# A change to a kernel

A Trainium2 kernel in Tile for eight cores. Each change is traced through the code before it is run; then its result is given, and at the end why.

## The inputs

From the reference program:

~~~python
kernel_name = 'mk_prb_d1_jaxref_r4_87a0d9'
~~~

The reference program's inputs, by name, type and shape, before any split over the cores:

~~~text
L0_attn_x: bfloat16 [2, 2048, 256]
L0_attn_Wq: bfloat16 [256, 256]
L0_attn_bq: bfloat16 [256]
L0_attn_Wk: bfloat16 [256, 256]
L0_attn_bk: bfloat16 [256]
L0_attn_Wv: bfloat16 [256, 256]
L0_attn_bv: bfloat16 [256]
L0_attn_Wo: bfloat16 [256, 256]
L0_attn_bo: bfloat16 [256]
L0_attn_relative_k: bfloat16 [511, 16]
L0_attn_relative_v: bfloat16 [511, 16]
L0_ffn_router_w: bfloat16 [8, 256]
L0_ffn_gate_w: bfloat16 [8, 256, 512]
L0_ffn_gate_b: bfloat16 [8, 512]
L0_ffn_up_w: bfloat16 [8, 256, 512]
L0_ffn_up_b: bfloat16 [8, 512]
L0_ffn_down_w: bfloat16 [8, 512, 256]
L0_ffn_down_b: bfloat16 [8, 256]
~~~

## The kernel

This version passes the check below. Parts that the changes do not touch are left out, as marked.

~~~python
import numpy as np
import concourse.bass as bass
from concourse import mybir
BF = mybir.dt.bfloat16
F32 = mybir.dt.float32
I32 = mybir.dt.int32
ALU = mybir.AluOpType
ACT = mybir.ActivationFunctionType
AX = mybir.AxisListType
ENG = mybir.EngineType
NB = 16
NCH = 8
UMIN = -796
TW = 1308
WMIN = -831
A1W = 768
NW1 = 448
NW2 = 708
EXT = 1535
SUM_LO, SUM_HI = 1e-25, 1e25
def input_shard_spec():
    return {"L0_attn_x": ("core_a", None, None)}
def band_kind(c, rb):
    lo, hi = 256 * c, 256 * c + 255
    if rb * 128 - hi > 255:
        return 1
    if rb * 128 + 127 - lo < -766:
        return -1
    return 0
def consts():
# ... lines 31 to 47 left out
    for q in range(128):
        k, h2 = q % 32, (q // 32) % 2
        for kind in range(3):
            if k < 16 or (kind == 0 and k == 16) or (kind == 2 and k == 18):
                mk[q, kind, h2] = 1.0
    parts.append(mk.reshape(128, 6))
    m32 = np.zeros((128, 2))
    for q in range(128):
        for a in range(2):
            if q % 32 < 16 or q % 32 == 16 + 2 * a:
                m32[q, a] = 1.0
    parts.append(m32)
    m8 = np.zeros((128, 8))
    for q in range(128):
        m8[q, q // 16] = 1.0
    parts.append(m8)
    parts.append(np.ones((128, 1)))
    er = np.zeros((128, 2, 4))
    for a in range(2):
        for j in range(4):
            er[32 * j + 16 + 2 * a, a, j] = 1.0
    parts.append(er.reshape(128, 8))
    sc = np.zeros((128, 4))
    for j in range(4):
        sc[32 * j + 16, j] = 1.0
    parts.append(sc)
    mj = np.zeros((128, 4))
    for q in range(128):
        if q % 32 < 16:
            mj[q, q // 32] = 1.0
    parts.append(mj)
    return np.concatenate(parts, axis=1).astype(np.float32)
def kernel(tc, ins, outs):
    nc = tc.nc
# ... lines 82 to 85 left out
    CT = nc.inline_tensor(consts(), name="consts_tab")
    per_cm = tc.sbuf_pool(name="per", bufs=1)
    per = per_cm.__enter__()
    work_cm = tc.sbuf_pool(name="work", bufs=2)
    work = work_cm.__enter__()
    dram_cm = tc.tile_pool(name="dram", bufs=1, space=bass.MemoryType.DRAM)
    dram = dram_cm.__enter__()
    w_cm = tc.sbuf_pool(name="wts", bufs=2)
    wpool = w_cm.__enter__()
    pp_cm = tc.sbuf_pool(name="pp", bufs=4)
    ppool = pp_cm.__enter__()
    mid_cm = tc.sbuf_pool(name="mid", bufs=1)
    mid = mid_cm.__enter__()
    pro_cm = tc.sbuf_pool(name="pro", bufs=1)
    pro = pro_cm.__enter__()
    ps_s_cm = tc.psum_pool(name="ps_s", bufs=2)
    ps_s = ps_s_cm.__enter__()
    ps_v_cm = tc.psum_pool(name="ps_v", bufs=1)
    ps_v = ps_v_cm.__enter__()
    ps_m_cm = tc.psum_pool(name="ps_m", bufs=1)
    ps_m = ps_m_cm.__enter__()
    wsb = {}
    for nme in ("Wq", "Wk", "Wv", "Wo"):
        wsb[nme] = (mid if nme == "Wo" else pro).tile([128, 2, 256], BF, name="w_" + nme)
    xb = pro.tile([128, NB, 256], BF, name="xb")
    def load_w(nme, eng=None):
        (eng or nc.sync).dma_start(out=wsb[nme][:], in_=ins["L0_attn_" + nme].rearrange("(o p) d -> p o d", p=128))
    def load_x(g, eng):
        eng.dma_start(out=xb[:, 4 * g:4 * g + 4], in_=x[0, 512 * g:512 * g + 512].rearrange("(b p) d -> p b d", p=128))
    G4 = (2, 3, 1, 0)
    cf = per.tile([128, 361], F32, name="cf")
    nc.scalar.dma_start(out=cf[:], in_=CT[:, :])
    load_w("Wq")
    load_x(2, nc.scalar)
    q64 = (nc.sync.partition_id() % 4) * 64
    xo = per.tile([128, 4, 256], BF, name="xo")
    for ch in range(2):
        src = x[0].rearrange("(t c r) d -> c r t d", t=4, c=2, r=256)[ch]
        nc.sync.dma_start(out=xo[64 * ch:64 * ch + 64], in_=src[bass.ds(q64, 64)])
    rel8 = pro.tile([8, 2, 16], BF, name="rel8")
    rel2 = pro.tile([2, 16], BF, name="rel2")
    for a, t in ((0, 0), (1, 510)):
        nc.scalar.dma_start(out=rel8[:, a], in_=relk[t:t + 1].to_broadcast([8, 16]))
        nc.scalar.dma_start(out=rel2[a:a + 1], in_=relk[t:t + 1])
    bkk = pro.tile([4, 4, 16], BF, name="bkk")
    nc.scalar.dma_start(out=bkk[:], in_=ins["L0_attn_bk"].rearrange("(t h k) -> t h k", t=4, h=4))
    bq44 = pro.tile([4, 4, 16], BF, name="bq44")
    nc.scalar.dma_start(out=bq44[:], in_=ins["L0_attn_bq"].rearrange("(t h k) -> t h k", t=4, h=4))
    load_w("Wk")
    load_w("Wv")
    load_x(3, nc.sync)
    load_x(1, nc.sync)
    bv3 = pro.tile([128, 256], BF, name="bv3")
    nc.sync.dma_start(out=bv3[:], in_=ins["L0_attn_bv"][:].unsqueeze(0).to_broadcast([128, 256]))
    rv2 = per.tile([128, 2, 16], BF, name="rv2")
# ... lines 141 to 143 left out
    rk_sb = pro.tile([128, 4, 16], BF, name="rk_sb")
    nc.sync.dma_start(out=rk_sb[:, 0:3], in_=relk[0:384].rearrange("(t p) k -> p t k", p=128))
    nc.sync.dma_start(out=rk_sb[0:127, 3], in_=relk[384:511])
    bq16 = pro.tile([16, 16], BF, name="bq16")
    nc.sync.dma_start(out=bq16[:], in_=ins["L0_attn_bq"].rearrange("(h k) -> h k", h=16))
    gub = pro.tile([32, 2, 128], BF, name="gub")
# ... lines 150 to 152 left out
    def load_expert(e):
        gw = wpool.tile([128, 2, 512], BF, name="gw")
        uw = wpool.tile([128, 2, 512], BF, name="uw")
        dw = wpool.tile([128, 4, 256], BF, name="dw")
        nc.sync.dma_start(out=gw[:], in_=ins["L0_ffn_gate_w"][e].rearrange("(k p) f -> p k f", p=128))
        nc.sync.dma_start(out=uw[:], in_=ins["L0_ffn_up_w"][e].rearrange("(k p) f -> p k f", p=128))
        nc.sync.dma_start(out=dw[:], in_=ins["L0_ffn_down_w"][e].rearrange("(k p) f -> p k f", p=128))
        experts[e] = (gw, uw, dw)
    ext_v = dram.tile([EXT, 16], BF, name="ext_v")
# ... lines 162 to 166 left out
    def load_A(dst, w0, n):
        base = evf[bass.ds((192 + w0 - q64) * 16, n * 16)]
        src = bass.AP(base.tensor, base.offset, [[16, 128], [1, n * 16]], runtime_checks=base.runtime_checks, dep_tracking_offset=base.dep_tracking_offset)
        nc.sync.dma_start(out=dst, in_=src)
    A1 = per.tile([128, NW1 * 16], BF, name="A1")
# ... lines 172 to 175 left out
    dbo = mid.tile([9, 256], BF, name="dbo")
    nc.sync.dma_start(out=dbo[0:8], in_=ins["L0_ffn_down_b"][:, :])
    nc.sync.dma_start(out=dbo[8:9], in_=ins["L0_attn_bo"][:].unsqueeze(0))
    rw = mid.tile([8, 256], BF, name="rw")
    nc.sync.dma_start(out=rw[:], in_=ins["L0_ffn_router_w"][:, :])
    pro_man = tc.manual_schedule(engines={ENG.PE, ENG.Activation, ENG.DVE, ENG.Pool})
    pro_man.__enter__()
    eps = per.tile([128, 1], F32, name="eps")
    nc.vector.memset(eps[:], -0.5)
    warm = pro.tile([128, 1], F32, name="warm")
    nc.scalar.activation(warm[:], eps[:], ACT.Exp)
    wqP = pro.tile([128, 2, 16, 32], BF, name="wqP")
    wkP = pro.tile([128, 2, 16, 32], BF, name="wkP")
    wqR = mid.tile([128, 2, 16, 2, 16], BF, name="wqR")
    wvT = pro.tile([128, 2, 256], BF, name="wvT")
    nc.gpsimd.memset(wqP[:], 0.0)
    nc.gpsimd.memset(wkP[:], 0.0)
    bkd = pro.tile([4, 4, 32], F32, name="bkd")
    nc.vector.memset(bkd[:], 4.0)
    bqf = pro.tile([4, 4, 32], F32, name="bqf")
    nc.vector.memset(bqf[:], 0.0)
    pf = mid.tile([128, 4, 9], F32, name="pf")
    nc.vector.memset(pf[:], 1.0)
    cb = per.tile([128, 361], BF, name="cb")
    nc.vector.tensor_copy(cb[:], cf[:])
    identf = cf[:, 0:128]
    ident = cb[:, 0:128]
    ssel = cb[:, 256:320].rearrange("p (j m) -> p j m", j=2)
    mr = cb[:, 320:324]
    mq = cb[:, 324:328]
    m32 = cf[:, 334:336]
    m8 = cf[:, 336:344]
    onesf = cf[:, 344:345]
    selc = cf[:, 353:357]
    mj = cf[:, 357:361]
    Kb = per.tile([128, 4, 2048], BF, name="Kb")
    Vb = per.tile([128, NB, 288], BF, name="Vb")
    Vl = per.tile([128, 8, 288], BF, name="Vl")
    Vh = per.tile([128, 12, 288], BF, name="Vh")
    def vones(vt):
        nc.gpsimd.memset(vt[:, :, 16:272:17], 1.0)
        nc.gpsimd.memset(vt[:, :, 272:288], 1.0)
    def vview(vt, k):
        return vt[:, k, 0:272].rearrange("p (h k) -> p h k", h=16)[:, :, 0:16]
    vones(Vb)
    rot = [0]
    def misc(shape, dt=F32):
        return ps_m.tile(shape, dt, name="m")
    def psum(shape, dt=F32):
        rot[0] += 1
        k = rot[0] % 4
        return misc(shape, dt) if k == 3 else ps_v.tile(shape, dt, name=("av", "ar0", "ar1")[k])
    def ln_stats(src, key):
        mv = pro.tile([128, 4, 2], F32, name="mv", bufs=5)
        st = pro.tile([128, 4, 6], F32, name="bnst", bufs=2)
        for j in range(4):
            nc.vector.bn_stats(st[:, j], src[:, j])
        for j in range(4):
            nc.vector.bn_aggr(mv[:, j], st[:, j])
        ve = pro.tile([128, 4], F32, name="ve", bufs=5)
        nc.vector.tensor_scalar_add(ve[:], mv[:, :, 1], 1e-5)
        rs = (mid if key == "o" else pro).tile([128, 4], F32, name="rs" + key)
        nc.gpsimd.tensor_tensor(rs[:], ve[:], eps[:].to_broadcast([128, 4]), op=ALU.pow)
        return mv, rs
    def ln_shift(mv, rs, key):
        nm = (mid if key == "o" else pro).tile([128, 4], F32, name="nm" + key)
        nc.vector.scalar_tensor_tensor(nm[:], mv[:, :, 0], -1.0, rs[:], ALU.mult, ALU.mult)
        return nm
    def ln_apply(dst, src, mv, rs, nm):
        for j in range(4):
            if j % 2:
                nc.scalar.activation(dst[:, j], src[:, j], ACT.Identity, bias=nm[:, j:j + 1], scale=rs[:, j:j + 1])
            else:
                nc.vector.tensor_scalar(dst[:, j], src[:, j], mv[:, j, 0:1], rs[:, j:j + 1], ALU.subtract, ALU.mult)
    def to_cols(dst, src):
        pt = psum([128, 2, 512], BF)
        for kt in range(2):
            for j in range(4):
                nc.tensor.transpose(pt[:, kt, 128 * j:128 * j + 128], src[:, j, 128 * kt:128 * kt + 128], ident)
        return pt
    def wT(nme):
        pt = psum([128, 2, 256], BF)
        for o in range(2):
            for kt in range(2):
                nc.tensor.transpose(pt[:, kt, 128 * o:128 * o + 128], wsb[nme][:, o, 128 * kt:128 * kt + 128], ident)
        return pt
    pt = wT("Wq")
    v = pt[:].rearrange("p a (h k) -> p (a h) k", h=16)
    nc.scalar.copy(wqP[:].rearrange("p a h k -> p (a h) k")[:, :, 0:16], v)
    stats = {2: ln_stats(xb[:, 8:12], "2")}
    stats["o"] = ln_stats(xo, "o")
    rp = pro.tile([2, 8, 16], BF, name="rp")
# ... lines 268 to 270 left out
    bqr4 = pro.tile([4, 4, 2, 16], F32, name="bqr4")
    nc.vector.tensor_tensor(bqr4[:], bq44[:].unsqueeze(2).to_broadcast([4, 4, 2, 16]), rel8[0:4].unsqueeze(1).to_broadcast([4, 4, 2, 16]), op=ALU.mult)
    bqs4 = pro.tile([4, 4, 2], F32, name="bqs4")
# ... lines 274 to 277 left out
    rcol = pro.tile([128, 2], F32, name="rcol")
    nc.vector.tensor_copy(rcol[:], ptb[:])
    Rsel = pro.tile([128, 8, 2], BF, name="Rsel")
# ... lines 281 to 284 left out
    kbias = per.tile([128, 4], F32, name="kbias")
    nc.vector.tensor_scalar_mul(kbias[:], ptf[:, 0:4], 0.25)
    qbias = per.tile([128, 4], F32, name="qbias")
    nc.vector.tensor_copy(qbias[:], ptf[:, 4:8])
    pr = psum([128, 2, 16, 2])
    for kt in range(2):
        for o in range(2):
            nc.tensor.matmul(pr[:, kt, 8 * o:8 * o + 8], wsb["Wq"][:, o, 128 * kt:128 * kt + 128], Rsel[:], start=True, stop=True)
    nc.scalar.copy(wqP[:].rearrange("p a h k -> p (a h) k")[:, :, 16:20:2], pr[:].rearrange("p a h v -> p (a h) v"))
    xn_o = pro.tile([128, 4, 256], BF, name="xn_o")
    xnT = per.tile([128, 2, 512], BF, name="xnT")
    nmo = ln_shift(*stats["o"], "o")
    ln_apply(xn_o, xo, *stats["o"], nmo)
    pto = to_cols(xnT, xn_o)
    nc.vector.tensor_copy(xnT[:, 0], pto[:, 0])
    nc.scalar.copy(xnT[:, 1], pto[:, 1])
    pt = wT("Wk")
    nc.scalar.copy(wkP[:].rearrange("p a h k -> p (a h) k")[:, :, 0:16], pt[:].rearrange("p a (h k) -> p (a h) k", h=16))
    xns, xbts = {}, {}
    def grp_norm(g):
        xn = pro.tile([128, 4, 256], BF, name="xn", bufs=2)
        nm = ln_shift(*stats[g], str(g))
        ln_apply(xn, xb[:, 4 * g:4 * g + 4], *stats[g], nm)
        xbT = pro.tile([128, 2, 512], BF, name="xbT", bufs=2)
        pt = to_cols(xbT, xn)
        nc.vector.tensor_copy(xbT[:], pt[:])
        xbts[g] = xbT
    bvl = bv3[:].rearrange("p (h k) -> p h k", h=16)
    rvb = [rv2[:, a].unsqueeze(1).to_broadcast([128, 16, 16]) for a in range(2)]
    def grp_k(g, tp):
        cs = slice(512 * g, 512 * g + 512)
        pk = ps_s.tile([128, 2, 512], F32, name="s")
        for i in range(2):
            tt = 2 * tp + i
            for kt in range(2):
                nc.tensor.matmul(pk[:, i], wkP[:, kt, 4 * tt:4 * tt + 4, :].rearrange("p h k -> p (h k)"), xbts[g][:, kt], start=kt == 0, stop=kt == 1)
        for i in range(2):
            tt = 2 * tp + i
            nc.scalar.activation(Kb[:, tt, cs], pk[:, i], ACT.Identity, bias=kbias[:, tt:tt + 1], scale=0.25)
    def grp_v(g, jp):
        pv = psum([128, 2, 256])
        for i in range(2):
            j = 2 * jp + i
            for kt in range(2):
                nc.tensor.matmul(pv[:, i], xbts[g][:, kt, 128 * j:128 * j + 128], wvT[:, kt], start=kt == 0, stop=kt == 1)
        for i in range(2):
            rb = 4 * g + 2 * jp + i
            nc.vector.tensor_tensor(vview(Vb, rb), pv[:, i].rearrange("p (h k) -> p h k", h=16), bvl, op=ALU.add)
        for i in range(2):
            rb = 4 * g + 2 * jp + i
            if rb >= 4:
                nc.gpsimd.tensor_tensor(vview(Vh, rb - 4), vview(Vb, rb), rvb[1], op=ALU.add)
    Qf = per.tile([128, 2, 4, 512], BF, name="Qf")
    Qall = pro.tile([128, 4, 512], BF, name="Qall")
    def own_q(hb):
        pq = psum([128, 512])
        for kt in range(2):
            nc.tensor.matmul(pq[:], wqP[:, kt, 4 * hb:4 * hb + 4].rearrange("p h k -> p (h k)"), xnT[:, kt], start=kt == 0, stop=kt == 1)
        if hb % 2:
            nc.vector.tensor_scalar_add(Qall[:, hb], pq[:], qbias[:, hb:hb + 1])
        else:
            nc.scalar.activation(Qall[:, hb], pq[:], ACT.Identity, bias=qbias[:, hb:hb + 1])
    vones(Vh)
    stats[3] = ln_stats(xb[:, 12:16], "3")
    grp_norm(2)
    own_q(0)
    own_q(1)
    pt = wT("Wv")
    nc.scalar.copy(wvT[:], pt[:])
    own_q(2)
    own_q(3)
    grp_k(2, 0)
    grp_k(2, 1)
    grp_norm(3)
    stats[1] = ln_stats(xb[:, 4:8], "1")
    grp_v(2, 0)
    grp_v(2, 1)
    grp_k(3, 0)
    grp_norm(1)
    stats[0] = ln_stats(xb[:, 0:4], "0")
    grp_k(3, 1)
    nc.vector.tensor_scalar_mul(Qf[:, 1], Qall[:], m32[:, 1:2])
    grp_v(3, 0)
    grp_v(3, 1)
    grp_norm(0)
    nc.vector.tensor_scalar_mul(Qf[:, 0], Qall[:], m32[:, 0:1])
    pt = psum([16, 512], BF)
    for t in range(4):
        n = 128 if t < 3 else 127
        nc.tensor.transpose(pt[:, 128 * t:128 * t + n], rk_sb[0:n, t], ident[0:n, 0:n])
    extT = pro.tile([16, EXT + 1], BF, name="extT")
    nc.vector.tensor_copy(extT[:, 257:768], pt[:, 0:511])
    nc.vector.tensor_copy(extT[:, 768:1279], pt[:, 0:511])
    nc.vector.tensor_copy(extT[:, 0:257], pt[:, 0:1].to_broadcast([16, 257]))
    nc.vector.tensor_copy(extT[:, 1279:1536], pt[:, 510:511].to_broadcast([16, 257]))
    ext_k = dram.tile([16, EXT + 1], BF, name="ext_k")
    nc.sync.dma_start(out=ext_k[:], in_=extT[:])
    T = per.tile([128, TW], BF, name="T")
    for hf in range(2):
        for i in range(4):
            r0 = 64 * hf + 16 * i
            nc.sync.dma_start(out=T[r0:r0 + 16, :], in_=ext_k[:, bass.ds(227 - 32 * hf - i - q64, TW)])
    grp_k(1, 0)
    grp_k(1, 1)
    grp_v(1, 0)
    grp_v(1, 1)
    grp_k(0, 0)
    grp_k(0, 1)
    grp_v(0, 0)
    grp_v(0, 1)
    bq4 = pro.tile([16, 8, 16], F32, name="bq4")
    nc.vector.tensor_copy(bq4[:], bq16[:].unsqueeze(1).to_broadcast([16, 8, 16]))
    pt = psum([128, 16])
    nc.tensor.transpose(pt[:], bq4[:].rearrange("h r k -> h (r k)"), identf[0:16, 0:16])
    bias = per.tile([128, 16], F32, name="bias")
    nc.vector.tensor_copy(bias[:], pt[:])
    pt = psum([128, 64], BF)
    for a in range(2):
        nc.tensor.transpose(pt[:, 32 * a:32 * a + 32], gub[:, a], ident[0:32, 0:32])
    gu = per.tile([128, 64], F32, name="gu")
    nc.vector.tensor_copy(gu[:], pt[:])
    gbh = per.tile([128, 32], F32, name="gbh")
    nc.vector.tensor_scalar_mul(gbh[:], gu[:, 0:32], 0.5)
    pt = wT("Wq")
    v = pt[:].rearrange("p a (h k) -> p (a h) k", h=16)
    nc.vector.tensor_copy(wqR[:].rearrange("p a h r k -> p (a h) r k"), v.unsqueeze(2).to_broadcast([128, 32, 2, 16]))
    Qk = per.tile([128, 4, 8, 2, 4, 32], BF, name="Qk")
    for j in range(4):
        for hb in range(4):
            nc.vector.tensor_scalar_mul(Qk[:, hb, :, :, j, :].rearrange("p c f l -> p (c f) l"), Qall[:, hb].rearrange("p (a l) -> p a l", l=32), mj[:, j:j + 1])
    E = per.tile([128, 8, 128], BF, name="E")
    nc.gpsimd.tensor_copy(E[:], cf[:, 345:353].unsqueeze(2).to_broadcast([128, 8, 128]))
    pro_man.__exit__(None, None, None)
    Qb = per.tile([128, 8, 8, 16, 4], BF, name="Qb")
    def qb_head(h):
        pq = misc([128, 8, 8, 2])
        for kt in range(2):
            for hf in range(2):
                for j in range(2):
                    rhs = xnT[:, kt].rearrange("p (c f g j i) -> p c f g j i", c=8, f=2, g=8, j=2)[:, :, hf, :, j, :]
                    r0 = 64 * hf + 32 * j
                    nc.tensor.matmul(pq[r0:r0 + 32], wqR[:, kt, h].rearrange("p r k -> p (r k)"), rhs, start=kt == 0, stop=kt == 1)
        for j in range(2):
            nc.vector.scalar_tensor_tensor(
                Qb[:, :, :, h, 2 * j:2 * j + 2].rearrange("p c g i -> p (c g) i"), pq[:].rearrange("p c g i -> p (c g) i"), bias[:, h:h + 1],
                mq[:, 2 * j:2 * j + 2].unsqueeze(1).to_broadcast([128, 64, 2]), ALU.add, ALU.mult)
    vones(Vl)
    for rb in range(8):
        nc.gpsimd.tensor_tensor(vview(Vl, rb), vview(Vb, rb), rvb[0], op=ALU.add)
    pro_cm.__exit__(None, None, None)
    late_cm = tc.sbuf_pool(name="late", bufs=1, reuse_waits="tile")
    late = late_cm.__enter__()
    A2 = late.tile([128, NW2 * 16], BF, name="A2")
    load_A(A2[:], 0, NW2)
    yat = late.tile([128, 4, 256], F32, name="yat")
    yo = late.tile([128, 1026], BF, name="yo")
    nc.vector.memset(yo[:, 1024:1026], 0.0)
    rng = late.tile([128, 4, 2], F32, name="rng")
    pw = per.tile([128, 4, 8], F32, name="pw")
    y = per.tile([128, 4, 256], F32, name="y")
    mvo, rso = stats["o"]
    xnf = yat
    for t in range(4):
        nc.gpsimd.tensor_scalar(xnf[:, t], xo[:, t], rso[:, t:t + 1], nmo[:, t:t + 1], ALU.mult, ALU.add)
    xnTf = mid.tile([128, 2, 512], F32, name="xnTf")
    rwf = mid.tile([8, 256], F32, name="rwf")
    nc.vector.tensor_copy(rwf[:], rw[:])
    dbf = mid.tile([9, 256], F32, name="dbf")
    nc.vector.tensor_copy(dbf[:], dbo[:])
    rwT = mid.tile([128, 2, 8], F32, name="rwT")
    lgT = mid.tile([8, 512], F32, name="lgT")
    pfT = mid.tile([9, 4, 128], F32, name="pfT")
    def router_x(kt):
        pt = misc([128, 512])
        for t in range(4):
            nc.tensor.transpose(pt[:, 128 * t:128 * t + 128], xnf[:, t, 128 * kt:128 * kt + 128], identf)
        nc.vector.tensor_copy(xnTf[:, kt], pt[:])
    def router_w():
        pt = misc([128, 2, 8])
        for kt in range(2):
            nc.tensor.transpose(pt[:, kt], rwf[:, 128 * kt:128 * kt + 128], identf[0:8, 0:8])
        nc.vector.tensor_copy(rwT[:], pt[:])
    def router_l():
        pt = misc([8, 512])
        for kt in range(2):
            nc.tensor.matmul(pt[:], rwT[:, kt], xnTf[:, kt], start=kt == 0, stop=kt == 1)
        nc.vector.tensor_copy(lgT[:], pt[:])
    def router_p():
        lg = mid.tile([128, 4, 8], F32, name="lg")
        pt = misc([128, 4, 8])
        for t in range(4):
            nc.tensor.transpose(pt[:, t], lgT[:, 128 * t:128 * t + 128], identf[0:8, 0:8])
        nc.vector.tensor_copy(lg[:], pt[:])
        top = mid.tile([128, 4, 8], F32, name="top")
        for t in range(4):
            nc.vector.max(top[:, t], lg[:, t])
        ex = mid.tile([128, 4, 8], F32, name="ex")
        nc.vector.tensor_tensor(ex[:], lg[:], top[:, :, 0:1].to_broadcast([128, 4, 8]), op=ALU.subtract)
        nc.scalar.activation(ex[:], ex[:], ACT.Exp)
        mk = mid.tile([128, 4, 8], F32, name="mk")
        nc.vector.tensor_tensor(mk[:], lg[:], top[:, :, 1:2].to_broadcast([128, 4, 8]), op=ALU.is_ge)
        z = mid.tile([128, 4, 2], F32, name="z")
        nc.vector.reduce_sum(z[:, :, 0:1], ex[:], axis=AX.X)
        nc.vector.tensor_tensor(ex[:], ex[:], mk[:], op=ALU.mult)
        nc.vector.reduce_sum(z[:, :, 1:2], ex[:], axis=AX.X)
        den = mid.tile([128, 4, 1], F32, name="den")
        nc.vector.scalar_tensor_tensor(den[:], z[:, :, 0:1], 1e-9, z[:, :, 1:2], ALU.mult, ALU.add)
        nc.vector.reciprocal(den[:], den[:])
        nc.vector.tensor_tensor(pf[:, :, 0:8], ex[:], den[:].to_broadcast([128, 4, 8]), op=ALU.mult)
        nc.vector.tensor_scalar_mul(pw[:], pf[:, :, 0:8], 0.5)
    def router_t():
        pt = misc([9, 4, 128])
        for t in range(4):
            nc.tensor.transpose(pt[:, t], pf[:, t], identf)
        nc.vector.tensor_copy(pfT[:], pt[:])
    def router_y(tp):
        pt = misc([128, 2, 256])
        for i in range(2):
            t = 2 * tp + i
            nc.tensor.matmul(pt[:, i], pfT[:, t], dbf[:], start=True, stop=True)
        for i in range(2):
            t = 2 * tp + i
            nc.vector.tensor_tensor(y[:, t], pt[:, i], xo[:, t], op=ALU.add)
    woc = yo[:, 0:1024].rearrange("p (o h k) -> p o h k", o=2, h=16)
    nc.gpsimd.memset(woc, 0.0)
    nc.gpsimd.tensor_copy(woc.rearrange("p o h k -> p (o h) k")[:, :, 0:16], wsb["Wo"][:].rearrange("p o (h k) -> p (o h) k", h=16))
    woP = per.tile([128, 4, 256], BF, name="woP")
    def wo_t():
        pt = misc([128, 4, 256], BF)
        for hb in range(4):
            for o in range(2):
                nc.tensor.transpose(pt[:, hb, 128 * o:128 * o + 128], woc[:, o, 4 * hb:4 * hb + 4, :].rearrange("p h k -> p (h k)"), ident)
        nc.vector.tensor_copy(woP[:], pt[:])
    hts = {}
    def ffn_up(e, f, pm, t0, n):
        gw, uw, _ = experts[e]
        if f == 0 and t0 == 0:
            hts[e] = work.tile([128, 4, 512], BF, name="hT", bufs=2)
# ... lines 523 to 528 left out
        gv = work.tile([128, 2, 256], BF, name="gv", bufs=2)
        nc.vector.tensor_copy(gv[:], pg[:])
        th = work.tile([128, 256], BF, name="th", bufs=3)
        nc.scalar.activation(th[:], gv[:, 0], ACT.Tanh, bias=gbh[:, j:j + 1], scale=0.5)
        nc.vector.tensor_scalar_add(gv[:, 1], gv[:, 1], gu[:, 32 + j:33 + j])
        a1 = work.tile([128, 256], BF, name="a1", bufs=4)
        nc.vector.scalar_tensor_tensor(a1[:], gv[:, 0], gu[:, j:j + 1], gv[:, 1], ALU.add, ALU.mult)
        nc.vector.tensor_scalar_add(th[:], th[:], 1.0)
        nc.gpsimd.tensor_tensor(hT[:, f, t0:t0 + n], th[:], a1[:], op=ALU.mult)
    def ffn_down(e, tp, pm):
        dw = experts[e][2]
        hT = hts[e]
        pd = pm([128, 2, 256])
        for i in range(2):
            t = 2 * tp + i
            for f in range(4):
                nc.tensor.matmul(pd[:, i], hT[:, f, 128 * t:128 * t + 128], dw[:, f], start=f == 0, stop=f == 3)
        for i in range(2):
            t = 2 * tp + i
            nc.vector.scalar_tensor_tensor(y[:, t], pd[:, i], pw[:, t, e:e + 1], y[:, t], ALU.mult, ALU.add)
    def ffn_quanta(e, pm, n):
        return [lambda f=f, t0=t0: ffn_up(e, f, pm, t0, n) for t0 in range(0, 512, n) for f in range(4)] + [lambda tp=tp: ffn_down(e, tp, pm) for tp in range(2)]
    def far(cc, rb):
        ks = [band_kind(2 * cc + a, rb) for a in range(2)]
        return ks[0] if ks[0] == ks[1] else 0
    def scores_band(c, rb):
        kind = band_kind(c, rb)
        s = ps_s.tile([128, 2, 16, 32], F32, name="s")
        sf = s[:].rearrange("p f h l -> p f (h l)")
        for hb in range(4):
            for hf in range(2):
                nc.tensor.matmul(sf[:, hf, 128 * hb:128 * hb + 128], Kb[:, hb, 128 * rb:128 * rb + 128], Qk[:, hb, c, hf].rearrange("p j l -> p (j l)"),
                                 start=hb == 0, stop=False, skip_group_check=True)
        if kind == 0:
            for g in range(8):
                u = 128 * rb - 256 * c - 4 * g - UMIN
                for hf in range(2):
                    nc.tensor.matmul(
                        s[:, hf, :, 4 * g:4 * g + 4], T[64 * hf:64 * hf + 64, u:u + 128],
                        Qb[64 * hf:64 * hf + 64, c, g].rearrange("p h i -> p (h i)"),
                        start=False, stop=g == 7, skip_group_check=True)
        else:
            a = (kind + 1) // 2
            for j in range(4):
                for hf in range(2):
                    nc.tensor.matmul(s[:, hf, j:16:4, :], E[:, 4 * a + j, :], Qf[:, a, :, 64 * c + 32 * hf:64 * c + 32 * hf + 32],
                                     start=False, stop=j == 3, skip_group_check=True)
        return s
    def scores_far(cc, rb, jp):
        a = 0 if far(cc, rb) < 0 else 1
        s = ps_s.tile([128, 2, 4, 128], F32, name="s")
        for hb in range(4):
            for j2 in range(2):
                r0 = 32 * (2 * jp + j2)
                nc.tensor.matmul(s[:, j2, hb], Kb[r0:r0 + 32, hb, 128 * rb:128 * rb + 128], Qf[r0:r0 + 32, a, hb, 128 * cc:128 * cc + 128],
                                 start=hb == 0, stop=hb == 3, skip_group_check=True, tile_position=(r0, 0))
        return s
    def flat(ap):
        return ap.rearrange("p a b c -> p (a b c)")
    def step_scores(cc, rb, use):
        for i in range(2):
            use(i, scores_far(cc, rb, i) if far(cc, rb) else scores_band(2 * cc + i, rb))
    def step_exp(cc, rb, mid=None):
        P = ppool.tile([128, 2, 1024], BF, name="P")
        def use(i, s):
            nc.scalar.activation(P[:, i], flat(s[:]), ACT.Exp)
            if i == 0 and mid:
                mid()
        step_scores(cc, rb, use)
        return P
    def alloc_acc():
        return ps_v.tile([128, 512], F32, name="av"), [ps_v.tile([128, 512], F32, name="ar%d" % i) for i in range(2)]
    def order(cc):
        f = [rb for rb in range(NB) if far(cc, rb)]
        b = [rb for rb in range(NB) if not far(cc, rb)]
        if cc == 0:
            return [8, 9, 10, 11, 12, 13, 14, 15, 0, 6, 1, 7, 2, 3, 4, 5]
        o = []
        while f or b:
            if b:
                o.append(b.pop(0))
            if f and len(f) * 2 >= len(b):
                o.append(f.pop(0))
        return o
    orders = [order(cc) for cc in range(4)]
# ... lines 614 to 645 left out
    def finish_steps(cc, acc):
        av, ar = acc
        st = {}
        o2 = work.tile([128, 2, 8, 16, 4], BF, name="o2", bufs=1)
        for i in range(2):
            nc.vector.tensor_tensor(o2[:, i].rearrange("p g h i -> p (g h) i"), ar[i][:].rearrange("p (a i) -> p a i", i=4), mr.unsqueeze(1).to_broadcast([128, 128, 4]), op=ALU.mult)
        def fin2():
            avv = av[:].rearrange("p (b i f g l) -> p b i f g l", b=4, i=2, f=2, g=8)
            for ct in range(4):
                for hf in range(2):
                    for i in range(2):
                        o = o2[:, i].rearrange("p g (b c) l -> p b c g l", c=4)[:, :, ct]
                        nc.tensor.matmul(avv[32 * ct:32 * ct + 32, :, i, hf], ssel[:, hf], o, start=False, stop=True, skip_group_check=True)
            avs = work.tile([128, 512], F32, name="avs", bufs=1)
            nc.vector.tensor_scalar(avs[:], av[:], 3e38, -3e38, ALU.min, ALU.max)
            st["avs"] = avs
        def fin3():
            pt = misc([128, 4, 4])
            for hb in range(4):
                nc.tensor.matmul(pt[:, hb], st["avs"][:, 128 * hb:128 * hb + 128], selc, start=True, stop=True)
            rc = work.tile([128, 16], F32, name="rc", bufs=1)
            nc.vector.reciprocal(rc[:], pt[:].rearrange("p b c -> p (b c)"))
            rx = work.tile([128, 16, 32], F32, name="rx", bufs=1)
            nc.vector.tensor_copy(rx[:], rc[:].unsqueeze(2).to_broadcast([128, 16, 32]))
            nc.vector.reduce_max(rng[:, cc, 0:1], rc[:], axis=AX.X)
            nc.vector.tensor_reduce(rng[:, cc, 1:2], rc[:], axis=AX.X, op=ALU.min)
            st["rx"] = rx
        def fin3b():
            pb = misc([128, 512])
            for hb in range(4):
                nc.tensor.matmul(pb[:, 128 * hb:128 * hb + 128], st["rx"][:, 4 * hb:4 * hb + 4].rearrange("p c k -> p (c k)"), identf, start=True, stop=True)
            st["at"] = work.tile([128, 4, 128], BF, name="at", bufs=1)
            nc.vector.tensor_tensor(st["at"][:].rearrange("p b l -> p (b l)"), st["avs"][:], pb[:], op=ALU.mult)
        def fin4():
            py = misc([128, 256])
            for hb in range(4):
                nc.tensor.matmul(py[:], st["at"][:, hb], woP[:, hb], start=hb == 0, stop=hb == 3)
            nc.vector.tensor_copy(yat[:, cc], py[:])
        return [fin2, fin3, fin3b, fin4]
    mrow = dram.tile([NCH, 1024], BF, name="mrow")
    def redo(cc):
        mxt = ppool.tile([128, 2, 1024], BF, name="P")
        mx = mxt[:].rearrange("p i (f h l) -> p i f h l", f=2, h=16)
        for rb in range(NB):
            def upd(i, s):
                if far(cc, rb):
                    for j2 in range(2):
                        for k in range(2):
                            for hf in range(2):
                                d = mx[:, k, hf, 2 * i + j2:16:4, :]
                                v = s[:, j2, :, 64 * k + 32 * hf:64 * k + 32 * hf + 32]
                                if rb == 0:
                                    nc.vector.tensor_copy(d, v)
                                else:
                                    nc.vector.tensor_tensor(d, v, d, op=ALU.max)
                else:
                    d, v = flat(mx[:, i]), flat(s[:])
                    if rb == 0:
                        nc.vector.tensor_copy(d, v)
                    else:
                        nc.vector.tensor_tensor(d, v, d, op=ALU.max)
            step_scores(cc, rb, upd)
        for k in range(2):
            c = 2 * cc + k
            m8t = work.tile([128, 8], F32, name="m8t", bufs=1)
            pt = misc([128, 1024], BF)
            mf = flat(mx[:, k])
            for b in range(8):
                nc.tensor.transpose(pt[:, 128 * b:128 * b + 128], mf[:, 128 * b:128 * b + 128], ident)
            nc.vector.reduce_max(m8t[:], pt[:].rearrange("p (k r) -> p k r", k=8), axis=AX.X)
            mn = work.tile([128, 8], BF, name="mn", bufs=1)
            nc.vector.tensor_scalar_mul(mn[:], m8t[:], -1.0)
            nc.sync.dma_start(out=mrow[c].rearrange("(b p) -> p b", p=128), in_=mn[:])
            srcf = mrow[c:c + 1].rearrange("o (f b j l) -> o f b j l", f=2, b=4, j=4)
            for j in range(4):
                for hf in range(2):
                    nc.sync.dma_start(out=Qk[32 * j + 17:32 * j + 18, :, c, hf, j, :], in_=srcf[:, hf, :, j, :])
                    for a in range(2):
                        nc.sync.dma_start(out=Qf[32 * j + 17:32 * j + 18, a, :, 64 * c + 32 * hf:64 * c + 32 * hf + 32], in_=srcf[:, hf, :, j, :])
        acc = alloc_acc()
        for rb in orders[cc]:
            step_pv(cc, rb, step_exp(cc, rb), acc)
        for stp in finish_steps(cc, acc):
            stp()
    def send(t):
        src = yo[:, 256 * t:256 * t + 258]
        every = late.tile([128, 8, 258], BF, name="every", bufs=2)
        with tc.collective(replica_groups=[list(range(8))], shared_outs=[every[:]], sems=1) as cl:
            (recv,) = cl.sems
            cl.remote_dma_broadcast_einops(every[:], src, remote_sem=recv, repeat="R p f -> S p R f")
            cl.wait_inc(recv, 16, acquire=[every[:]])
        return every
    ov = out[:, :, :].rearrange("b (t c q r) d -> b t c r q d", t=4, c=2, q=4)
    def store(every, t, engs):
        k = 0
        for ch in range(2):
            for b in range(2):
                engs[k % len(engs)].dma_start(out=ov[b, t, ch], in_=every[64 * ch:64 * ch + 64, 4 * b:4 * b + 4, 0:256])
                k += 1
    def combine(ts):
        for t in ts:
            nc.vector.tensor_tensor(yo[:, 256 * t:256 * t + 256], y[:, t], yat[:, t], op=ALU.add)
    def check_range():
        mm = work.tile([128, 2], F32, name="mm")
        nc.vector.reduce_max(mm[:, 0:1], rng[:, :, 0], axis=AX.X)
        nc.vector.tensor_reduce(mm[:, 1:2], rng[:, :, 1], axis=AX.X, op=ALU.min)
        ok = work.tile([128, 1], F32, name="ok")
        nc.vector.tensor_scalar(ok[:], mm[:, 0:1], 1.0 / SUM_LO, None, ALU.is_le)
        nc.vector.scalar_tensor_tensor(yo[:, 1024:1025], mm[:, 1:2], 1.0 / SUM_HI, ok[:], ALU.is_ge, ALU.mult)
    def guard(every):
        okc = work.tile([128, 1], F32, name="okc")
        nc.vector.tensor_reduce(okc[:], every[:, :, 256], axis=AX.X, op=ALU.min)
        pc = misc([1, 1])
        nc.tensor.matmul(pc[:], okc[:], onesf, start=True, stop=True)
        cnt = work.tile([1, 1], I32, name="cnt")
        nc.vector.tensor_copy(cnt[:], pc[:])
        rv = nc.values_load(cnt[0:1, 0:1], min_val=0, max_val=128)
        with tc.If(rv < 128):
            for cc in range(4):
                redo(cc)
            for t in range(4):
                combine([t])
                store(send(t), t, [nc.sync])
    fillers = []
    for e in range(8):
        qs = ffn_quanta(e, misc, 256)
        if e >= 1 and e < 7:
            fillers += [lambda e=e, q0=qs[0]: (load_expert(e + 1), q0())] + qs[1:]
        else:
            fillers += qs
    nfill = len(fillers)
    todo = []
    pvq = []
    accs = {}
    man_cm = tc.manual_schedule(engines={ENG.PE, ENG.Activation})
    man_cm.__enter__()
    def drain_pv(keep, most):
        while len(pvq) > keep and most > 0 and not (todo and todo[0].__name__ == "fin2"):
            cc, rb, P = pvq.pop(0)
            if rb == orders[cc][0]:
                accs[cc] = alloc_acc()
            step_pv(cc, rb, P, accs[cc])
            most -= 1
            if rb == orders[cc][-1]:
                todo.extend(finish_steps(cc, accs[cc]))
    early = [lambda h=h: qb_head(h) for h in range(16)]
    route = [lambda: router_x(0), lambda: router_x(1), wo_t, router_w, router_l, router_p, router_t] + [lambda tp=tp: router_y(tp) for tp in range(2)]
    for i, r in enumerate(route):
        fillers.insert(2 * i + 1, r)
# ... lines 795 to 798 left out
    def fill():
        if fillers and credit[0] >= 0.999:
            credit[0] -= 1
            fillers.pop(0)()
    for k in range(64):
        cc, rb = k // NB, orders[k // NB][k % NB]
        if k < 8:
            for _ in range(2):
                early.pop(0)()
        else:
            credit[0] += 1.9 if far(cc, rb) else wband
            if k == 59:
                credit[0] = 99
        fill()
        pvq.append((cc, rb, step_exp(cc, rb)))
        hold = False
        if todo:
            hold = todo[0].__name__ == "fin2"
            todo.pop(0)()
        else:
            fill()
        if not hold:
            drain_pv(1, 2)
        if k == 59:
            while fillers:
                fillers.pop(0)()
        if k in (61, 62, 63):
            t = k - 61
# ... lines 827 to 829 left out
    while todo:
        todo.pop(0)()
    check_range()
    combine([3])
    last = send(3)
    store(last, 3, [nc.sync, nc.scalar])
    guard(last)
    man_cm.__exit__(None, None, None)
    for cm in (ps_m_cm, ps_v_cm, ps_s_cm, late_cm, mid_cm, pp_cm, w_cm, dram_cm, work_cm, per_cm):
        cm.__exit__(None, None, None)
~~~

## The check

Each version is built for the chip and then run in the instruction-level simulator with its race detector on. The run must end, and the outputs must be finite and agree with the reference within bounds. A version can fail by a data race, a semaphore race, a deadlock, NaN or inf, wrong values, a read of memory that it has not written, or a refusal by the build. The simulator fills memory that was never written with NaN and refuses most reads of bytes that still belong to an earlier tile. Tile gives a tile its slot at its first write; tiles of one tag take their slots in the order in which the code first writes them, while other ready work may be reordered; a deadlock over slots is found when the kernel is built.

## Change 1, to the kernel above

~~~diff
--- before.py
+++ after.py
@@ -71,10 +71,10 @@
     for j in range(4):
         sc[32 * j + 16, j] = 1.0
     parts.append(sc)
-    mj = np.zeros((128, 4))
+    mj = np.zeros((128, 2))
     for q in range(128):
         if q % 32 < 16:
-            mj[q, q // 32] = 1.0
+            mj[q, q // 32 % 2] = 1.0
     parts.append(mj)
     return np.concatenate(parts, axis=1).astype(np.float32)
 def kernel(tc, ins, outs):
@@ -113,7 +113,7 @@
     def load_x(g, eng):
         eng.dma_start(out=xb[:, 4 * g:4 * g + 4], in_=x[0, 512 * g:512 * g + 512].rearrange("(b p) d -> p b d", p=128))
     G4 = (2, 3, 1, 0)
-    cf = per.tile([128, 361], F32, name="cf")
+    cf = per.tile([128, 359], F32, name="cf")
     nc.scalar.dma_start(out=cf[:], in_=CT[:, :])
     load_w("Wq")
     load_x(2, nc.scalar)
@@ -196,7 +196,7 @@
     nc.vector.memset(bqf[:], 0.0)
     pf = mid.tile([128, 4, 9], F32, name="pf")
     nc.vector.memset(pf[:], 1.0)
-    cb = per.tile([128, 361], BF, name="cb")
+    cb = per.tile([128, 359], BF, name="cb")
     nc.vector.tensor_copy(cb[:], cf[:])
     identf = cf[:, 0:128]
     ident = cb[:, 0:128]
@@ -207,7 +207,7 @@
     m8 = cf[:, 336:344]
     onesf = cf[:, 344:345]
     selc = cf[:, 353:357]
-    mj = cf[:, 357:361]
+    mj = cf[:, 357:359]
     Kb = per.tile([128, 4, 2048], BF, name="Kb")
     Vb = per.tile([128, NB, 288], BF, name="Vb")
     Vl = per.tile([128, 8, 288], BF, name="Vl")
@@ -301,14 +301,14 @@
     pt = wT("Wk")
     nc.scalar.copy(wkP[:].rearrange("p a h k -> p (a h) k")[:, :, 0:16], pt[:].rearrange("p a (h k) -> p (a h) k", h=16))
     xns, xbts = {}, {}
-    def grp_norm(g):
-        xn = pro.tile([128, 4, 256], BF, name="xn", bufs=2)
+    def grp_apply(g):
+        xns[g] = pro.tile([128, 4, 256], BF, name="xn", bufs=4)
         nm = ln_shift(*stats[g], str(g))
-        ln_apply(xn, xb[:, 4 * g:4 * g + 4], *stats[g], nm)
-        xbT = pro.tile([128, 2, 512], BF, name="xbT", bufs=2)
-        pt = to_cols(xbT, xn)
-        nc.vector.tensor_copy(xbT[:], pt[:])
-        xbts[g] = xbT
+        ln_apply(xns[g], xb[:, 4 * g:4 * g + 4], *stats[g], nm)
+    def grp_t(g):
+        xbts[g] = pro.tile([128, 2, 512], BF, name="xbT", bufs=2)
+        pt = to_cols(xbts[g], xns[g])
+        nc.vector.tensor_copy(xbts[g][:], pt[:])
     bvl = bv3[:].rearrange("p (h k) -> p h k", h=16)
     rvb = [rv2[:, a].unsqueeze(1).to_broadcast([128, 16, 16]) for a in range(2)]
     def grp_k(g, tp):
@@ -335,39 +335,40 @@
             if rb >= 4:
                 nc.gpsimd.tensor_tensor(vview(Vh, rb - 4), vview(Vb, rb), rvb[1], op=ALU.add)
     Qf = per.tile([128, 2, 4, 512], BF, name="Qf")
-    Qall = pro.tile([128, 4, 512], BF, name="Qall")
+    Qall = mid.tile([128, 4, 512], BF, name="Qall")
     def own_q(hb):
         pq = psum([128, 512])
         for kt in range(2):
             nc.tensor.matmul(pq[:], wqP[:, kt, 4 * hb:4 * hb + 4].rearrange("p h k -> p (h k)"), xnT[:, kt], start=kt == 0, stop=kt == 1)
-        if hb % 2:
-            nc.vector.tensor_scalar_add(Qall[:, hb], pq[:], qbias[:, hb:hb + 1])
-        else:
-            nc.scalar.activation(Qall[:, hb], pq[:], ACT.Identity, bias=qbias[:, hb:hb + 1])
+        nc.scalar.activation(Qall[:, hb], pq[:], ACT.Identity, bias=qbias[:, hb:hb + 1])
     vones(Vh)
+    grp_apply(2)
     stats[3] = ln_stats(xb[:, 12:16], "3")
-    grp_norm(2)
+    pt = wT("Wv")
+    nc.scalar.copy(wvT[:], pt[:])
+    grp_t(2)
     own_q(0)
     own_q(1)
-    pt = wT("Wv")
-    nc.scalar.copy(wvT[:], pt[:])
-    own_q(2)
-    own_q(3)
+    grp_apply(3)
+    stats[1] = ln_stats(xb[:, 4:8], "1")
     grp_k(2, 0)
     grp_k(2, 1)
-    grp_norm(3)
-    stats[1] = ln_stats(xb[:, 4:8], "1")
+    grp_t(3)
     grp_v(2, 0)
+    grp_apply(1)
     grp_v(2, 1)
+    stats[0] = ln_stats(xb[:, 0:4], "0")
     grp_k(3, 0)
-    grp_norm(1)
-    stats[0] = ln_stats(xb[:, 0:4], "0")
+    grp_t(1)
+    own_q(2)
     grp_k(3, 1)
+    own_q(3)
+    grp_v(3, 0)
+    grp_apply(0)
+    grp_v(3, 1)
     nc.vector.tensor_scalar_mul(Qf[:, 1], Qall[:], m32[:, 1:2])
-    grp_v(3, 0)
-    grp_v(3, 1)
-    grp_norm(0)
-    nc.vector.tensor_scalar_mul(Qf[:, 0], Qall[:], m32[:, 0:1])
+    grp_k(1, 0)
+    grp_t(0)
     pt = psum([16, 512], BF)
     for t in range(4):
         n = 128 if t < 3 else 127
@@ -384,20 +385,22 @@
         for i in range(4):
             r0 = 64 * hf + 16 * i
             nc.sync.dma_start(out=T[r0:r0 + 16, :], in_=ext_k[:, bass.ds(227 - 32 * hf - i - q64, TW)])
-    grp_k(1, 0)
     grp_k(1, 1)
     grp_v(1, 0)
     grp_v(1, 1)
     grp_k(0, 0)
-    grp_k(0, 1)
-    grp_v(0, 0)
-    grp_v(0, 1)
     bq4 = pro.tile([16, 8, 16], F32, name="bq4")
     nc.vector.tensor_copy(bq4[:], bq16[:].unsqueeze(1).to_broadcast([16, 8, 16]))
     pt = psum([128, 16])
     nc.tensor.transpose(pt[:], bq4[:].rearrange("h r k -> h (r k)"), identf[0:16, 0:16])
     bias = per.tile([128, 16], F32, name="bias")
     nc.vector.tensor_copy(bias[:], pt[:])
+    grp_k(0, 1)
+    grp_v(0, 0)
+    grp_v(0, 1)
+    pt = wT("Wq")
+    v = pt[:].rearrange("p a (h k) -> p (a h) k", h=16)
+    nc.vector.tensor_copy(wqR[:].rearrange("p a h r k -> p (a h) r k"), v.unsqueeze(2).to_broadcast([128, 32, 2, 16]))
     pt = psum([128, 64], BF)
     for a in range(2):
         nc.tensor.transpose(pt[:, 32 * a:32 * a + 32], gub[:, a], ident[0:32, 0:32])
@@ -405,13 +408,6 @@
     nc.vector.tensor_copy(gu[:], pt[:])
     gbh = per.tile([128, 32], F32, name="gbh")
     nc.vector.tensor_scalar_mul(gbh[:], gu[:, 0:32], 0.5)
-    pt = wT("Wq")
-    v = pt[:].rearrange("p a (h k) -> p (a h) k", h=16)
-    nc.vector.tensor_copy(wqR[:].rearrange("p a h r k -> p (a h) r k"), v.unsqueeze(2).to_broadcast([128, 32, 2, 16]))
-    Qk = per.tile([128, 4, 8, 2, 4, 32], BF, name="Qk")
-    for j in range(4):
-        for hb in range(4):
-            nc.vector.tensor_scalar_mul(Qk[:, hb, :, :, j, :].rearrange("p c f l -> p (c f) l"), Qall[:, hb].rearrange("p (a l) -> p a l", l=32), mj[:, j:j + 1])
     E = per.tile([128, 8, 128], BF, name="E")
     nc.gpsimd.tensor_copy(E[:], cf[:, 345:353].unsqueeze(2).to_broadcast([128, 8, 128]))
     pro_man.__exit__(None, None, None)
@@ -428,6 +424,10 @@
             nc.vector.scalar_tensor_tensor(
                 Qb[:, :, :, h, 2 * j:2 * j + 2].rearrange("p c g i -> p (c g) i"), pq[:].rearrange("p c g i -> p (c g) i"), bias[:, h:h + 1],
                 mq[:, 2 * j:2 * j + 2].unsqueeze(1).to_broadcast([128, 64, 2]), ALU.add, ALU.mult)
+    Qk = per.tile([128, 4, 8, 2, 2, 32], BF, name="Qk")
+    def qk(hb):
+        for j in range(2):
+            nc.vector.tensor_scalar_mul(Qk[:, hb, :, :, j, :].rearrange("p c f l -> p (c f) l"), Qall[:, hb].rearrange("p (a l) -> p a l", l=32), mj[:, j:j + 1])
     vones(Vl)
     for rb in range(8):
         nc.gpsimd.tensor_tensor(vview(Vl, rb), vview(Vb, rb), rvb[0], op=ALU.add)
@@ -556,9 +556,13 @@
         s = ps_s.tile([128, 2, 16, 32], F32, name="s")
         sf = s[:].rearrange("p f h l -> p f (h l)")
         for hb in range(4):
-            for hf in range(2):
-                nc.tensor.matmul(sf[:, hf, 128 * hb:128 * hb + 128], Kb[:, hb, 128 * rb:128 * rb + 128], Qk[:, hb, c, hf].rearrange("p j l -> p (j l)"),
-                                 start=hb == 0, stop=False, skip_group_check=True)
+            for f0 in range(2):
+                for j2 in range(2):
+                    hf = f0 ^ j2
+                    o = 128 * hb + 64 * j2
+                    nc.tensor.matmul(sf[:, hf, o:o + 64], Kb[64 * j2:64 * j2 + 64, hb, 128 * rb:128 * rb + 128],
+                                     Qk[64 * j2:64 * j2 + 64, hb, c, hf].rearrange("p j l -> p (j l)"),
+                                     start=hb == 0 and f0 == 0, stop=False, skip_group_check=True)
         if kind == 0:
             for g in range(8):
                 u = 128 * rb - 256 * c - 4 * g - UMIN
@@ -719,7 +723,7 @@
             srcf = mrow[c:c + 1].rearrange("o (f b j l) -> o f b j l", f=2, b=4, j=4)
             for j in range(4):
                 for hf in range(2):
-                    nc.sync.dma_start(out=Qk[32 * j + 17:32 * j + 18, :, c, hf, j, :], in_=srcf[:, hf, :, j, :])
+                    nc.sync.dma_start(out=Qk[32 * j + 17:32 * j + 18, :, c, hf, j % 2, :], in_=srcf[:, hf, :, j, :])
                     for a in range(2):
                         nc.sync.dma_start(out=Qf[32 * j + 17:32 * j + 18, a, :, 64 * c + 32 * hf:64 * c + 32 * hf + 32], in_=srcf[:, hf, :, j, :])
         acc = alloc_acc()
@@ -788,7 +792,11 @@
             most -= 1
             if rb == orders[cc][-1]:
                 todo.extend(finish_steps(cc, accs[cc]))
-    early = [lambda h=h: qb_head(h) for h in range(16)]
+    def q_rest():
+        nc.vector.tensor_scalar_mul(Qf[:, 0], Qall[:], m32[:, 0:1])
+    early = [q_rest] + [lambda h=h: qb_head(h) for h in range(16)]
+    for hb in range(4):
+        early.insert(5 + 4 * hb, lambda hb=hb: qk(hb))
     route = [lambda: router_x(0), lambda: router_x(1), wo_t, router_w, router_l, router_p, router_t] + [lambda tp=tp: router_y(tp) for tp in range(2)]
     for i, r in enumerate(route):
         fillers.insert(2 * i + 1, r)
@@ -802,15 +810,15 @@
             fillers.pop(0)()
     for k in range(64):
         cc, rb = k // NB, orders[k // NB][k % NB]
-        if k < 8:
-            for _ in range(2):
-                early.pop(0)()
-        else:
+        if k >= 8:
             credit[0] += 1.9 if far(cc, rb) else wband
             if k == 59:
                 credit[0] = 99
         fill()
         pvq.append((cc, rb, step_exp(cc, rb)))
+        for _ in range(3):
+            if early:
+                early.pop(0)()
         hold = False
         if todo:
             hold = todo[0].__name__ == "fin2"
~~~

### Trace

1. Hunks in order.
   - consts/cf/cb: `mj` goes from 4 columns to 2, the table from 361 to 359.
   - `grp_norm` is split into `grp_apply` and `grp_t`; tag `xn` goes from 2 to 4 slots, `xbT` stays at 2.
   - `Qall` moves from `pro` to `mid`; `own_q` always evacuates on ScalarE.
   - The prologue is reordered (`wT("Wv")`, `own_q(2)`, `own_q(3)`, `grp_k(1, 0)`, bias block, `wqR`).
   - `Qk` shrinks to `[128, 4, 8, 2, 2, 32]`, written by `qk(hb)`; the `Qf[:, 0]` write moves to `q_rest`.
   - `scores_band`: K=128 products become K=64 products, two row halves, both banks of `s`.
   - `redo`: index `j % 2`.
   - `early`: 21 entries, three per trip, after `step_exp`.

2. Constants. The old slice `357:361` ends the table, so two fewer columns give 359 and `cf[:, 357:359]`. Row q=40 has q%32=8 and 40//32%2=1, so column 1 is set; row 72 gives column 0. Both tiles and the concatenated table agree on 359.

3. Space. `xn` costs 2048 B per partition per slot, so two more add 4096 B to `pro`; moving `Qall` removes 4096 B. `mid` gains 4096 B. `Qk` falls from 16384 to 8192 B in `per`. The sum falls by about 4 KiB, both before and after `late` replaces `pro`.

4. Do the `xbT` slots wait on something later? Groups arrive as 2, 3, 1, 0. The third tile, in `grp_t(1)`, needs group 2 released; its readers `grp_k(2, 0)`, `grp_k(2, 1)`, `grp_v(2, 0)` and `grp_v(2, 1)` all stand earlier. The fourth, in `grp_t(0)`, needs group 3; `grp_k(3, 1)`, `grp_v(3, 0)` and `grp_v(3, 1)` stand earlier, with `grp_k(1, 0)` between. Neither slot wait points forward. `xn` has one slot per group.

5. Are statistics ready? `grp_apply(2)` follows `stats = {2: ...}`; `stats[3]`, `stats[1]` and `stats[0]` each stand before `grp_apply` of the same group. `mv` and `ve` have five slots for five calls. `wvT` is copied before `grp_v(2, 0)`. PSUM rotation shifts, but every `psum()` result is consumed next to its producer, so one slot per tag suffices.

6. `Qall` and `Qf`. `Qf[:, 1]` is multiplied after `own_q(3)`, when all four `hb` are written. `Qf[:, 0]` comes from `early[0]`, run at k=0 after `step_exp`. Does anything read it sooner? At k=0 the block is cc=0, rb=8: 1024-255 and 1024-511 both exceed 255, so `far` is 1 and a=1, reading `Qf[:, 1]`. Blocks rb 8 to 15 for k 0 to 7 are all of that kind. `Qall` lies in `mid`, so closing `pro` does not free it.

7. `early`. Seventeen entries plus four inserts at 5, 9, 13, 17 give 21; three a trip finishes at k=6. The first near block is k=8, rb=0, so `Qb` and all four `Qk` parts are traced before their readers. `qk` reads `Qall[:, hb]` as 16 groups of 32, matching (c f)=16, and writes all 128 partitions for j=0 and 1. No element of `Qk` stays unwritten.

8. Do the numbers of `scores_band` survive? Column `o = 128 * hb + 64 * j2`, inner j·32+l, is head 4hb+2·j2+j. Rows 64·j2 to 64·j2+63 hold that head at 32(2·j2+j), and `mj` keeps only its 16 rows. The dropped half contributed zeros. `redo` writes row 32j+17 with column j%2, consistent with that layout. The arithmetic is intact.

9. Start flags. With hb=0, f0=0: j2=0 writes bank 0 columns 0–63 with start; j2=1 writes bank 1 columns 64–127 with start. At f0=1 the other halves are written with start false onto cleared bits and overwrite. Each bank gets one start, first in issue order.

10. Bank use across row tiles. `s` is 4096 B: bank 0 for hf=0, bank 1 for hf=1. For one hb the sequence is:
   - rows 0–63 → bank 0
   - rows 64–127 → bank 1
   - rows 0–63 → bank 1
   - rows 64–127 → bank 0

   Then hb=1 opens with rows 0–63 → bank 0. Can the second and third be in flight together? They use disjoint row groups and different weights. The Trainium skill's TensorE page describes matmuls on distinct row groups as running concurrently, about 4 ns apart. With N=64 each lasts longer than that, so the third can start when the first leaves rows 0–63, while the second is still draining into bank 1. The fourth and the next hb's first meet the same way on bank 0.

11. Does `hf = f0 ^ j2` prevent it? It separates the two members of each pair, but the second member of every pair and the first of the next share a bank. The boundary with the next loop repeats it: hb=3 ends with rows 64–127 → bank 0, and for `kind == 0` the g=0, hf=0 product reads `T[0:64]` and writes bank 0. Before the change every K=128 product took all rows, and the row-tiled `T` and `scores_far` products kept one bank per row tile.

12. Is there an ordering? Both writes are on TensorE in one tile, and two TensorE instructions get queue order only. The skill's PSUM page states that different row tiles may not access one bank at the same time, that software must ensure the synchronization, and that a violation raises a collision error or gives silently wrong sums. In-order start and end of matmuls does not exclude overlap. No wait stands between these products.

13. Remaining places. ScalarE reads `s` only after its last product. `wqR`, `bias` and `gu` are written before `pro` closes. In `redo` the DMA shapes `[1, 4, 32]` still agree.

14. Weighing. Layout, slots, space and first reads hold. The one fault is two row tiles writing one bank with queue order alone, first reached at the first near block, k=8 (cc=0, rb=0). It does not depend on a rare schedule. What stays uncertain is whether the detector treats TensorE queue order as enough across row tiles. The forecast is a PSUM bank conflict reported there.

Verdict before the run: it fails with a data race (chance of passing: 40 in 100).

### Result

The version failed with a data race.

~~~text
concourse.bass_interp.WorkerRaceCondition: Worker process crashed during simulation: 1 (exit code 1), 2 (exit code 1), 3 (exit code 1), 4 (exit code 1), 5 (exit code 1), 6 (exit code 1), 7 (exit code 1), 8 (exit code 1)
Worker 1 raised bass_rust.PsumBankConflict: PSUM bank conflict (core 0): PE WRITE(s_1137) and the earlier PE WRITE(s_1137) both use PSUM bank 1, partitions 0-31, and nothing orders them: the earlier instruction is PE instruction #1029 and engine PE is only synchronized with PE instructions through #969. PSUM collision: two Tensor Engine matmuls from different row tiles (stationary operands at SBUF partitions 64 and 0, tiling mode 64x128) write the same PSUM bank quadrant (partitions 0-127 and 0-127) without ordering. The PE array runs different row tiles of one tiling mode concurrently; on trn [cut]
Prior Instruction I-1139 :  PE Matmult out=[dt.float32@s_1137_set+576:[[1024, 128], [1, 64]]] in=[dt.bfloat16@Qk_612_set+262208:[[4096, 64], [1, 64]], dt.bfloat16@Kb_210_set+524288:[[8192, 64], [1, 128]]] start_tensor_calc=True stop_tensor_calc=False tile_size=(64, 128) tile_position=(64, 0) ldweights=False  layer=timed_kernel
Current Instruction I-1140 :  PE Matmult out=[dt.float32@s_1137_set+512:[[1024, 128], [1, 64]]] in=[dt.bfloat16@Qk_612_set+64:[[4096, 64], [1, 64]], dt.bfloat16@Kb_210_set:[[8192, 64], [1, 128]]] start_tensor_calc=False stop_tensor_calc=False tile_size=(64, 128) tile_position=(0, 0) ldweights=False  layer=timed_kernel
Prior Instruction Traceback:
File "kernel.py", line 818, in kernel
pvq.append((cc, rb, step_exp(cc, rb)))
File "kernel.py", line 601, in step_exp
step_scores(cc, rb, use)
File "kernel.py", line 594, in step_scores
use(i, scores_far(cc, rb, i) if far(cc, rb) else scores_band(2 * cc + i, rb))
~~~

## Trying a fix

Steps 10 to 12 found it. I-1139 (rows 64, s_1137_set+576) and I-1140 (rows 0, s_1137_set+512) are the hb=0 second and third products, both in bank 1. PE is synchronized only through #969, short of #1029; queue order does not cover two row tiles.

~~~diff
--- before.py
+++ after.py
@@ -303,5 +303,5 @@
     xns, xbts = {}, {}
     def grp_apply(g):
-        xns[g] = pro.tile([128, 4, 256], BF, name="xn", bufs=4)
+        xns[g] = pro.tile([128, 4, 256], BF, name="xn", bufs=2)
         nm = ln_shift(*stats[g], str(g))
         ln_apply(xns[g], xb[:, 4 * g:4 * g + 4], *stats[g], nm)
@@ -336,5 +336,5 @@
                 nc.gpsimd.tensor_tensor(vview(Vh, rb - 4), vview(Vb, rb), rvb[1], op=ALU.add)
     Qf = per.tile([128, 2, 4, 512], BF, name="Qf")
-    Qall = mid.tile([128, 4, 512], BF, name="Qall")
+    Qall = pro.tile([128, 4, 512], BF, name="Qall")
     def own_q(hb):
         pq = psum([128, 512])
@@ -425,8 +425,12 @@
                 Qb[:, :, :, h, 2 * j:2 * j + 2].rearrange("p c g i -> p (c g) i"), pq[:].rearrange("p c g i -> p (c g) i"), bias[:, h:h + 1],
                 mq[:, 2 * j:2 * j + 2].unsqueeze(1).to_broadcast([128, 64, 2]), ALU.add, ALU.mult)
-    Qk = per.tile([128, 4, 8, 2, 2, 32], BF, name="Qk")
+    Qk = per.tile([128, 4, 8, 2, 4, 32], BF, name="Qk")
+    for j2 in range(2):
+        nc.gpsimd.memset(Qk[64 * j2:64 * j2 + 64, :, :, :, 2 - 2 * j2:4 - 2 * j2, :].rearrange("p b c f j l -> p (b c f) (j l)"), 0.0)
     def qk(hb):
-        for j in range(2):
-            nc.vector.tensor_scalar_mul(Qk[:, hb, :, :, j, :].rearrange("p c f l -> p (c f) l"), Qall[:, hb].rearrange("p (a l) -> p a l", l=32), mj[:, j:j + 1])
+        for j in range(4):
+            r0 = 64 * (j // 2)
+            nc.vector.tensor_scalar_mul(Qk[r0:r0 + 64, hb, :, :, j, :].rearrange("p c f l -> p (c f) l"), Qf[r0:r0 + 64, 1, hb].rearrange("p (a l) -> p a l", l=32), mj[r0:r0 + 64, j % 2:j % 2 + 1])
+    nc.vector.tensor_scalar_mul(Qf[:, 0], Qall[:], m32[:, 0:1])
     vones(Vl)
     for rb in range(8):
@@ -557,11 +561,7 @@
         sf = s[:].rearrange("p f h l -> p f (h l)")
         for hb in range(4):
-            for f0 in range(2):
-                for j2 in range(2):
-                    hf = f0 ^ j2
-                    o = 128 * hb + 64 * j2
-                    nc.tensor.matmul(sf[:, hf, o:o + 64], Kb[64 * j2:64 * j2 + 64, hb, 128 * rb:128 * rb + 128],
-                                     Qk[64 * j2:64 * j2 + 64, hb, c, hf].rearrange("p j l -> p (j l)"),
-                                     start=hb == 0 and f0 == 0, stop=False, skip_group_check=True)
+            for hf in range(2):
+                nc.tensor.matmul(sf[:, hf, 128 * hb:128 * hb + 128], Kb[:, hb, 128 * rb:128 * rb + 128], Qk[:, hb, c, hf].rearrange("p j l -> p (j l)"),
+                                 start=hb == 0, stop=False, skip_group_check=True)
         if kind == 0:
             for g in range(8):
@@ -724,5 +724,5 @@
             for j in range(4):
                 for hf in range(2):
-                    nc.sync.dma_start(out=Qk[32 * j + 17:32 * j + 18, :, c, hf, j % 2, :], in_=srcf[:, hf, :, j, :])
+                    nc.sync.dma_start(out=Qk[32 * j + 17:32 * j + 18, :, c, hf, j, :], in_=srcf[:, hf, :, j, :])
                     for a in range(2):
                         nc.sync.dma_start(out=Qf[32 * j + 17:32 * j + 18, a, :, 64 * c + 32 * hf:64 * c + 32 * hf + 32], in_=srcf[:, hf, :, j, :])
@@ -793,7 +793,5 @@
             if rb == orders[cc][-1]:
                 todo.extend(finish_steps(cc, accs[cc]))
-    def q_rest():
-        nc.vector.tensor_scalar_mul(Qf[:, 0], Qall[:], m32[:, 0:1])
-    early = [q_rest] + [lambda h=h: qb_head(h) for h in range(16)]
+    early = [lambda h=h: qb_head(h) for h in range(16)]
     for hb in range(4):
         early.insert(5 + 4 * hb, lambda hb=hb: qk(hb))
~~~

Full-row products return to scores_band, so among 64-row products each bank has one row tile. Qk regains four columns; a memset zeroes the opposite halves, and Qf's second plane serves as source because mj keeps only rows below 16. Qall in pro and two xn slots bring space back to the first version's; each xn slot's readers stand earlier. The 20 early entries still end at k=6. The remaining risk is a second fault in the reordered prologue. Chance of passing: 86 in 100.

The patched version passed the check.

The run confirms that no two unordered 64-row tiles now meet in a bank; the patched version was not run on a chip. The patch cures the fault. It gives up the K=64 `Kb`/`Qk` products, the two-column `Qk`, the `Qf[:, 0]` write in `early`, `Qall` in `mid` and two of four `xn` slots. The slot and pool moves were not tested alone. The reordered prologue, the two-column `mj` and the `qk` entries in `early` stay. No other place to mend shows in the printed lines.

## Why change 1 failed

The deciding rule is on the Trainium skill's PSUM page: different row tiles may not access one bank at the same time, and software must order them. Before the change the K=128 products took all rows, and the `T` products kept rows 64·hf on bank hf.

A chip would be harmed too: the PSUM page measures error 1004 at four or more fp32 columns per matmul, and these have 64. This kernel was not run on a chip.

The trace in hindsight. Steps 10 to 12 decided it, and they hold. Step 14 placed the first meeting at the first near block, and the printed offsets agree.

Step 14 left open whether the detector accepts TensorE queue order across row tiles; the message settles that it does not. The later meetings that steps 10 and 11 name on bank 0 were not reached, since simulation stopped at the first pair. They follow from the same rule, and the patched version has neither: its `Kb`/`Qk` products take all rows, and its `T` products keep one bank per row tile. No deciding step rested on left-out lines.

To carry over. When a full K=128 matmul is split into row tiles, list row tile and PSUM bank for consecutive products, including each loop boundary. Alternating banks inside a pair is not enough if another product, next or later, puts a different row tile of the same tiling mode on the same bank and the same 32-partition quadrants with nothing but queue order between them.
